# A change to a kernel

A Trainium2 kernel in raw Bass. Each change is traced through the code before it is run; then its result is given, and at the end why.

## The inputs

The reference program's inputs, by name, type and shape:

~~~text
x: float32 [3125, 256]
src: int32 [50000]
dst: int32 [50000]
edge_type_8: int32 [50000]
L0_gnn_Wqkv: float32 [256, 768]
L0_gnn_bqkv: float32 [768]
L0_gnn_ln_attn_g: float32 [256]
L0_gnn_ln_attn_b: float32 [256]
L0_gnn_ln_res_g: float32 [256]
L0_gnn_ln_res_b: float32 [256]
L0_gnn_W_in: float32 [256, 1024]
L0_gnn_b_in: float32 [1024]
L0_gnn_W_out: float32 [1024, 256]
L0_gnn_b_out: float32 [256]
L1_gnn_basis: float32 [4, 256, 256]
L1_gnn_comp: float32 [8, 4]
L1_gnn_loop_w: float32 [256, 256]
L1_gnn_h_bias: float32 [256]
L1_gnn_ln_gamma: float32 [256]
L1_gnn_ln_beta: float32 [256]
~~~

## The kernel

This version passes the check below. Parts that the changes do not touch are left out, as marked.

~~~python
import concourse.bass as bass
from concourse import mybir
from contextlib import ExitStack
FP32 = mybir.dt.float32
BF16 = mybir.dt.bfloat16
I32 = mybir.dt.int32
I16 = mybir.dt.int16
ALU = mybir.AluOpType
ACT = mybir.ActivationFunctionType
AX = mybir.AxisListType
RMAX = bass.bass_isa.ReduceOp.max
N, D = 3125, 256
E = 50000
H = 8
DH = D // H
FF = 4 * D
R, NB = 8, 4
EPS = 1e-5
SCALE = float(D) ** -0.5
P = 128
NBLK = -(-N // P)
NP = NBLK * P
LASTP = N - (NBLK - 1) * P
CH = 5
NCH = NBLK // CH
T = 8
PAIRS = T // 2
EP = 128
GE = EP * T
G = -(-E // GE)
# ... lines 31 to 33 left out
WIN = 128
# ... lines 35 to 37 left out
KW = D + H
AW = D + H
# ... lines 40 to 48 left out
    def did(self, ins):
        self.n += 1
        self.inside += 1
        return ins.then_inc(self.sem, 1)
# ... lines 53 to 59 left out
    def wait(self):
        self.eng.wait_ge(self.sem, self.base + self.n)
def program(nc, x, src, dst, edge_type, Wqkv, bqkv, ga, ba, gr, br, W_in, b_in, W_out, b_out,
# ... lines 63 to 70 left out
    h_all = nc.dram_tensor("h_all", (NP * R, D), FP32).ap()
    x_v = x[0:N - LASTP, :].rearrange("(b p) d -> p b d", p=P)
    ctx = ExitStack()
    with ctx:
        def sb(name, shape, dt=FP32):
            return ctx.enter_context(nc.sbuf_tensor(name, shape, dt))
        def sem(name):
            return ctx.enter_context(nc.semaphore(name))
        ps = ctx.enter_context(nc.psum_tensor("ps", [128, 8, 512], FP32))
        xs = sb("xs", [P, NBLK * D])
# ... lines 81 to 98 left out
        win = sb("win", [128, 2, FF])
# ... lines 100 to 105 left out
        rowb = sb("rowb", [P, 4, D])
# ... lines 107 to 121 left out
            def cut(shape, dt=FP32, parts=128):
                n = 1
                for s in shape:
                    n *= s
                words = n if dt in (FP32, I32) else (n + 1) // 2
                v = A[0:parts, at[0]:at[0] + words]
                at[0] += words
                assert at[0] <= AWORDS, at[0]
                if dt != FP32:
                    v = v.bitcast(dt)
                if len(shape) == 1:
                    return v
                names = "abcd"[:len(shape)]
                pat = "p (%s) -> p %s" % (" ".join(names), " ".join(names))
                return v.rearrange(pat, **{c: s for c, s in zip(names[1:], shape[1:])})
# ... lines 137 to 139 left out
        with nc.Block() as block:
            cut = carve()
            NST, NH, NK, NR = 6, 10, 4, 3
# ... lines 143 to 183 left out
            def _(sp):
# ... lines 185 to 254 left out
            def _(pool):
# ... lines 256 to 293 left out
            def _(act):
# ... lines 295 to 307 left out
                def relu(c, blocks):
                    act.wait_ge(st_ready, c + 1)
                    for b in blocks:
                        j = b % CH
                        nc.scalar.activation(x_block(hs, b), x_block(xs, b), ACT.Relu,
                                             bias=nm[:, j:j + 1], scale=rs[:, j:j + 1]).then_inc(h_ready, 1)
                def features(b):
                    act.wait_ge(hT_in_psum, b + 1)
                    if b >= 2:
                        act.wait_ge(qkv_ready, b - 1)
                    for k in range(2):
                        last = nc.scalar.activation(hT[:, b % 2, k, :], ps[:, b % 2, k * P:(k + 1) * P], ACT.Identity,
                                                    bias=cols[:, 1, k:k + 1], scale=cols[:, 0, k:k + 1])
                    last.then_inc(hT_ready, 1)
                def diagonals(r):
# ... lines 323 to 327 left out
                    for n in range(NB):
                        last = nc.scalar.activation(diag[:, r % 2, n, :], ident[:, :], ACT.Copy, scale=cmpb[:, r * NB + n:r * NB + n + 1])
# ... lines 330 to 386 left out
            def _(pe):
                def parts(w, k):
                    return ((2, 2 * D, w[:, k, 0::2, :]), (4, D, w[:, k, 1, :]))
                def turn(b):
                    pe.wait_ge(hn_ready, b + 1)
                    if b >= 2:
                        pe.wait_ge(hT_ready, b - 1)
                    for k in range(2):
                        last = nc.tensor.transpose(ps[:, b % 2, k * P:k * P + P], hn[:, b % NH, k * 128:k * 128 + 128], ident[:, :])
                    last.then_inc(hT_in_psum, 1)
                def project(b):
# ... lines 398 to 400 left out
                    for half in range(2):
                        for k in range(2):
                            bank, n, w = parts(wq, k)[half]
                            last = nc.tensor.matmul(ps[:, bank + b % 2, 0:n], hT[:, b % 2, k, :], w,
                                                    start=(k == 0), stop=(k == 1))
                    last.then_inc(qkv_ready, 1)
                def relation(r):
# ... lines 408 to 410 left out
                    for n in range(NB):
                        last = nc.tensor.matmul(ps[:, 6 + r % 2, :], diag[:, r % 2, n, :], base[:, n, :, :],
# ... lines 413 to 426 left out
            def _(dve):
# ... lines 428 to 466 left out
                def normalize(c):
                    lo, hi = of_chunk(c)
                    dve.wait_ge(dev_ready, H_COUNT[c])
                    own.did(nc.vector.reciprocal(rsb[:, lo:hi], rsb[:, lo:hi]))
                    own.wait()
                    for b in range(*CHUNKS[c]):
                        if b >= NH:
                            dve.wait_ge(hT_in_psum, b - NH + 1)
                        nc.vector.tensor_scalar(hn[:, b % NH, :], x_block(hs, b), mvb[:, b % CH, 0:1],
                                                rsb[:, b % CH:b % CH + 1], ALU.subtract, ALU.mult).then_inc(hn_ready, 1)
# ... lines 477 to 529 left out
                def relation(n):
# ... lines 531 to 533 left out
                    if m == 0:
                        dve.wait_ge(s_basis, 32)
                        nc.vector.tensor_scalar(w, base[:, 0, :, :], c, None, ALU.mult).then_inc(w_done, 1)
                    else:
                        dve.wait_ge(w_done, n)
                        nc.vector.scalar_tensor_tensor(out=w, in0=base[:, m, :, :], scalar=c, in1=w,
                                                       op0=ALU.mult, op1=ALU.add).then_inc(w_done, 1)
# ... lines 541 to 588 left out
                nc.vector.tensor_tensor(nbias[:, :], nmr[:, 0:1], nmr[:, 1:2], ALU.mult).then_inc(var_ready, 1)
# ... lines 590 to 596 left out
        HALF_ROOT = 0x5F3759DF - (1 << 22) - (1 << 31)
        def root(own, var, h, t, r):
            own.did(nc.vector.tensor_scalar(h, var, 0.5, 0.5 * EPS, ALU.mult, ALU.add))
            own.wait()
            own.did(nc.vector.tensor_scalar(t.bitcast(I32), h.bitcast(I32), 1, None, ALU.logical_shift_right))
            own.wait()
            own.did(nc.vector.tensor_scalar(r.bitcast(I32), t.bitcast(I32), -1.0, float(HALF_ROOT), ALU.mult, ALU.add))
            own.wait()
            for _ in range(3):
                own.did(nc.vector.scalar_tensor_tensor(out=t, in0=r, scalar=r, in1=h, op0=ALU.mult, op1=ALU.mult))
# ... lines 607 to 612 stand in the diff
        with nc.Block() as block:
            cut = carve()
            rowbuf = cut([2 * T, 2 * D + H])
# ... lines 616 to 623 left out
            yn = cut([2, D])
            yT = cut([2, 2, P])
            gT = cut([2, FF // 128, P])
            h1T = cut([2, 2, P])
            h1s = cut([2, D])
# ... lines 629 to 635 stand in the diff
            drow_in = [sem(f"dst_row_in{u}") for u in range(2)]
            row_in = [sem(f"rows_in{j}") for j in range(2 * PAIRS)]
# ... lines 638 to 644 left out
            yn_ready, y_turned, yT_ready = sem("yn_ready"), sem("y_turned"), sem("yT_ready")
            hid_psum, hid_ready, ff_psum, ff_taken = sem("hidden_psum"), sem("hidden_ready"), sem("ff_psum"), sem("ff_taken")
            st_ready, h1_ready, h1_turned, h1T_ready = sem("x2_statistics"), sem("h1_ready"), sem("h1_turned"), sem("h1T_ready")
            h1_kept, msg_psum, msg_taken, rel_zeroed = sem("h1_kept"), sem("msg_psum"), sem("msg_taken"), sem("rel_zeroed")
            msg_out = [sem(f"msg_out{n}") for n in range(2)]
            special_over = sem("special_over")
# ... lines 651 to 659 stand in the diff
                m = hid_of(v)
                return m - 1 if m else None
            def out_of(v):
                return (v - FIRST - 1) // 2 if v >= FIRST and v % 2 else None
            LASTV = G - 1
            LASTM = hid_of(LASTV)
            def x_of(m):
                return xs[:, m * D:(m + 1) * D]
            def h_of(m):
                return hs[:, m * D:(m + 1) * D]
# ... lines 670 to 746 left out
            def maxima_vector(dve):
                own = Steps(dve, sem("maxima_dve"))
                dve.sem_inc(msc_used, 1)
                with dve.Fori(0, G) as g:
# ... lines 751 to 755 left out
                    nc.vector.tensor_reduce(msc.rearrange("p h t -> p t h"), gk32.rearrange("p t (h d) -> p t h d", d=DH),
                                            AX.X, ALU.add).then_inc(msc_ready, 1)
# ... lines 758 to 807 left out
            def general_tensor(pe):
                with pe.Fori(0, G) as g:
                    with pe.Fori(0, NWIN - 1) as w:
                        pe.wait_ge(gind_ready, g * (NWIN - 1) + w + 1)
                        pe.nop(nofuse=True)
                        for t in range(T):
                            last = nc.tensor.matmul(ps[:, 0, 0:AW], gind[:, t, :], gv[:, t, :], start=(t == 0), stop=(t == T - 1))
                        last.then_inc(gsum_ready, 1)
            def general_vector(dve):
# ... lines 817 to 822 left out
                with dve.Fori(0, G) as g:
# ... lines 824 to 831 left out
                    nc.vector.tensor_tensor(gsc, gsc, gsh, ALU.subtract).then_inc(gsc_ready, 1)
# ... lines 833 to 840 left out
                    with dve.Fori(0, NWIN - 1) as w:
# ... lines 842 to 850 left out
                        nc.vector.tensor_tensor(a_w, a_w, ps[:, 0, 0:AW], ALU.add).then_inc(gacc_done, 1)
# ... lines 852 to 856 left out
            def _(sp):
# ... lines 858 to 866 left out
                def load_keys(v):
                    u = v % 2
                    w = window(v)
                    if v >= 2:
                        sp.wait_ge(k_ready, PAIRS * (v - 1))
# ... lines 872 to 887 left out
                    sp.wait_ge(att_out, 16 * stores)
                    sp.dma_start(sums[:, m % 2, :], att[m * P:(m + 1) * P, :]).then_inc(sums_in[m % 2], 16)
# ... lines 890 to 895 stand in the diff
                load_keys(1)
                sp.wait_ge(zeros, 1)
                for v in range(G):
# ... lines 899 to 902 left out
                    if v >= 1 and before(v - 1) is not None:
# ... lines 904 to 908 left out
                    if v + 1 < G and hid_of(v + 1) is not None:
                        load_block(hid_of(v + 1), v)
# ... lines 911 to 921 stand in the diff
                    with pool.If(flag(pool, IS_WIDE)):
                        maxima_gpsimd(pool)
# ... lines 924 to 927 left out
                def gather(v):
                    u = v % 2
                    for t in range(T):
                        if t % 2 == 0 and v >= 2:
                            pool.wait_ge(agg_done, PAIRS * (v - 2) + t // 2 + 1)
# ... lines 933 to 935 left out
                        ).then_inc(row_in[u * PAIRS + t // 2], 16)
                def residual(m):
# ... lines 938 to 940 left out
                    nc.gpsimd.tensor_tensor(x_of(m), x_of(m), h_of(m), ALU.add).then_inc(x_added, 1)
                    pool.wait_ge(x_added, m + 1)
                    nc.gpsimd.tensor_tensor(x_of(m), x_of(m), rowb[:, 0, :], ALU.add).then_inc(x_ready, 1)
                def shift_result(m):
                    pool.wait_ge(h1_ready, m + 1)
                    nc.gpsimd.tensor_tensor(x_of(m), x_of(m), rowb[:, 3, :], ALU.add)
                for v in range(G):
                    gather(v)
                    if out_of(v) is not None:
                        m = out_of(v)
                        residual(m)
                        if m >= 1:
# ... lines 953 to 960 stand in the diff
                    with act.If(flag(act, IS_WIDE)):
# ... lines 962 to 965 left out
                def take(v):
# ... lines 967 to 969 left out
                    nc.scalar.activation(osum[:, v % 2, :], ps[:, AGG, 0:AW], ACT.Copy).then_inc(osum_ready, 1)
                def indicators(v):
                    act.wait_ge(turn_ready, v + 1)
                    if v >= 2:
                        act.wait_ge(agg_done, PAIRS * (v - 1))
                    for half in range(2):
                        nc.scalar.activation(ind[:, v % 2, 4 * half:4 * half + 4, :],
                                             ps[:, TURN, half * 2 * WIN:(half + 1) * 2 * WIN].bitcast(BF16).rearrange("p (t w) -> p t w", w=WIN),
                                             ACT.Copy).then_inc(ind_ready, 1)
                def weights(v, j):
                    at = v % 2 * T + 2 * j
                    act.wait_ge(k_used, PAIRS * v + j + 1)
# ... lines 982 to 997 stand in the diff
                    act.wait_ge(st_ready, m + 1)
                    if m >= 2:
                        act.wait_ge(h1_kept, m - 1)
                    nc.scalar.activation(h1s[:, m % 2, :], x_of(m), ACT.Relu, bias=nf[:, m % 2, :], scale=rf[:, m % 2, :]).then_inc(h1_ready, 1)
                def keep_h1(m):
                    act.wait_ge(h1_ready, m + 1)
                    nc.scalar.activation(h_of(m), h1s[:, m % 2, :], ACT.Copy).then_inc(h1_kept, 1)
                def h1_features(m):
                    act.wait_ge(h1_turned, m + 1)
                    nc.scalar.activation(h1T[:, m % 2, :, :], ps[:, bank_x(m), 0:2 * P].rearrange("p (k n) -> p k n", k=2),
                                         ACT.Copy).then_inc(h1T_ready, 1)
                def keep_messages(m, c):
                    act.wait_ge(msg_psum, 4 * m + c + 1)
                    if c == 0 and m >= 2:
                        act.wait_ge(msg_out[m % 2], 16 * (m // 2))
                    nc.scalar.activation(msg[:, m % 2, c * 512:(c + 1) * 512], ps[:, (bank_y(m), bank_x(m))[c % 2], :],
                                         ACT.Copy).then_inc(msg_taken, 1)
                indicators(0)
                for v in range(G):
# ... lines 1017 to 1036 left out
                    if out is not None:
                        relu(out)
                    if hid is None:
                        weights(v, 3)
                    if hid is not None:
                        gelu(hid, 0)
                        gelu(hid, 1)
                    if out is not None:
                        h1_features(out)
                        keep_h1(out)
# ... lines 1047 to 1064 stand in the diff
                with pe.If(flag(pe, SPECIAL)):
                    with pe.If(flag(pe, IS_WIDE)):
# ... lines 1067 to 1070 left out
                def turn(v):
                    if v >= 1:
                        pe.wait_ge(ind_ready, 2 * v)
                    tiles = indT[:, v % 2, :].rearrange("p (e t) -> p t e", t=T)
                    for t in range(T):
                        last = nc.tensor.transpose(ps[:, TURN, t * WIN // 2:(t + 1) * WIN // 2].bitcast(BF16),
                                                   tiles[:, t, :], identb[:, :])
                    last.then_inc(turn_ready, 1)
                def keys(v, j):
# ... lines 1080 to 1083 left out
                    if PAIRS * v + j >= 2:
                        pe.wait_ge(k_used, PAIRS * v + j - 1)
                    tiles = indT[:, u, :].rearrange("p (e t) -> p t e", t=T)
                    for t in (2 * j, 2 * j + 1):
                        for c in range(3):
                            last = nc.tensor.matmul(ps[:, t % 4, 0:KW], tiles[:, t, :], kwin[:, u, c * KW:(c + 1) * KW],
                                                    start=(c == 0), stop=(c == 2))
                    last.then_inc(k_ready, 1)
                def add_up(v, j):
                    pe.wait_ge(w_ready, PAIRS * v + j + 1)
# ... lines 1094 to 1096 left out
                    for t in (2 * j, 2 * j + 1):
                        last = nc.tensor.matmul(ps[:, AGG, 0:AW], ind[:, v % 2, t, :], rowbuf[:, v % 2 * T + t, D:2 * D + H],
                                                start=(t == 0), stop=(v == 0 and t == T - 1))
                    last.then_inc(agg_done, 1)
                def carry(v):
                    if v == 0:
                        pe.wait_ge(agg_done, PAIRS)
                        pe.sem_inc(win_done, 1)
                        return
                    pe.wait_ge(osum_ready, v)
                    pe.wait_ge(car_ready, v)
# ... lines 1108 to 1126 stand in the diff
                    pe.wait_ge(hid_ready, 2 * m + 2)
                    for f in range(FF // 128):
                        last = nc.tensor.matmul(ps[:, bank_y(m), 0:D], gT[:, m % 2, f, :], wout[:, f, :],
                                                start=(f == 0), stop=(f == FF // 128 - 1))
                    last.then_inc(ff_psum, 1)
                def turn_h1(m):
                    pe.wait_ge(h1_ready, m + 1)
                    for k in range(2):
                        last = nc.tensor.transpose(ps[:, bank_x(m), k * P:(k + 1) * P], h1s[:, m % 2, k * 128:(k + 1) * 128], ident[:, :])
                    last.then_inc(h1_turned, 1)
                def message(m, c):
                    if c == 0:
                        pe.wait_ge(h1T_ready, m + 1)
                    if c >= 2:
                        pe.wait_ge(msg_taken, 4 * m + c - 1)
                    for k in range(2):
                        last = nc.tensor.matmul(ps[:, (bank_y(m), bank_x(m))[c % 2], :], h1T[:, m % 2, k, :], wrel[:, k, c * 512:(c + 1) * 512],
                                                start=(k == 0), stop=(k == 1))
                    last.then_inc(msg_psum, 1)
# ... lines 1146 to 1148 left out
                for v in range(G):
# ... lines 1150 to 1172 left out
                    if out is not None:
# ... lines 1174 to 1177 left out
                    if out is not None:
                        message(out, 0)
                    carry(v)
                    if out is not None:
# ... lines 1182 to 1191 stand in the diff
                    feed(m)
                for m in range(LASTM + 1, NBLK):
                    turn_h1(m)
                    for c in range(4):
                        message(m, c)
            @block.vector
            def _(dve):
# ... lines 1199 to 1206 left out
                mid = Steps(dve, sem("mid_dve"))
                def to_window(v):
                    u = v % 2
                    dve.wait_ge(drow_in[u], 16 * (v // 2) + 16)
                    if v >= 2:
                        dve.wait_ge(k_ready, PAIRS * (v - 1))
                    nc.vector.tensor_scalar(indT[:, u, :], drow[:, u, :], wnode[:, v:v + 1], None,
                                            ALU.is_equal).then_inc(indT_ready, 1)
                def shift(j, reduced):
                    bank = 2 * (j % 2)
                    dve.wait_ge(own.sem, reduced)
                    nc.vector.tensor_tensor(sco[:, 2 * j:2 * j + 2, :], sco[:, 2 * j:2 * j + 2, :],
                                            ps[:, bank:bank + 2, D:KW], ALU.subtract).then_inc(k_used, 1)
                def weigh(v, j):
                    dve.wait_ge(exp_done, PAIRS * v + j + 1)
# ... lines 1222 to 1224 left out
                    nc.vector.tensor_tensor(vals, vals, b[:, :, 2 * D:2 * D + H].unsqueeze(3).broadcast_to([EP, 2, H, DH]),
                                            ALU.mult).then_inc(w_ready, 1)
                def prepare(m):
                    s_m = sums[:, m % 2, :]
                    dve.wait_ge(sums_in[m % 2], 16 * (m // 2) + 16)
                    mid.did(nc.vector.tensor_scalar(rec, s_m[:, D:AW], TINY, None, ALU.max))
                    mid.wait()
                    mid.did(nc.vector.reciprocal(rec, rec))
                    mid.wait()
                    s_h = s_m[:, 0:D].rearrange("p (h d) -> p h d", d=DH)
                    mid.did(nc.vector.tensor_tensor(s_h, s_h, rec.unsqueeze(2).broadcast_to([P, H, DH]), ALU.mult))
                    mid.wait()
                    nc.vector.tensor_tensor(h_of(m), h_of(m), s_m[:, 0:D], ALU.add).then_inc(x1_ready, 1)
                    dve.wait_ge(x1_ready, m + 1)
                    dve.nop(nofuse=True)
# ... lines 1240 to 1252 stand in the diff
                    nc.vector.tensor_tensor(x_of(m), x_of(m), ps[:, bank_y(m), 0:D], ALU.add).then_inc(ff_taken, 1)
                    dve.wait_ge(ff_taken, m + 1)
                    dve.nop(nofuse=True)
                    mid.did(nc.vector.bn_stats(stf, x_of(m)))
                    mid.wait()
                    dve.nop(nofuse=True)
                    mid.did(nc.vector.bn_aggr(mvf, stf))
                def scale_of(m):
                    mid.wait()
# ... lines 1262 to 1264 left out
                    nc.vector.scalar_tensor_tensor(out=nf[:, m % 2, :], in0=mvf[:, 0:1], scalar=-1.0, in1=rf[:, m % 2, :],
                                                   op0=ALU.mult, op1=ALU.mult).then_inc(st_ready, 1)
                to_window(0)
                nc.vector.memset(zero, 0.0).then_inc(zeros, 1)
                for v in range(G):
                    hid, out = hid_of(v), out_of(v)
                    u = v % 2
                    for j in range(PAIRS):
                        b = rowbuf[:, u * T + 2 * j:u * T + 2 * j + 2, :]
                        dve.wait_ge(row_in[u * PAIRS + j], 32 * (v // 2) + 32)
                        dve.wait_ge(k_ready, PAIRS * v + j + 1)
# ... lines 1276 to 1290 left out
                        if hid is not None and j == 0:
                            prepare(hid)
                        if hid is not None and j == 1:
                            normalize(hid)
                        if out is not None and j == 1:
                            statistics(out)
                        if out is not None and j == 2:
                            scale_of(out)
                weigh(LASTV, 3)
                statistics(LASTM)
# ... lines 1301 to 1307 stand in the diff
        with nc.Block() as block:
# ... lines 1309 to 1320 stand in the diff
            dl = cut([2, T])
            car = cut([2, WIN])
            osum = cut([2, D])
            row_in = [sem(f"messages_in{j}") for j in range(2 * PAIRS)]
            dl_ready, ind_ready, car_ready, agg_done = sem("dl_ready"), sem("ind1_ready"), sem("car1_ready"), sem("summed1")
            win_done, osum_ready, rel_out = sem("window1_done"), sem("osum1_ready"), sem("rel_out")
            h1c_ready, h1t_psum, h1T_ready = sem("h1_copied"), sem("h1_turned1"), sem("h1T1_ready")
            rel_in = [sem(f"rel_rows_in{n}") for n in range(2)]
            loop_psum, z_ready, g_ready = sem("loop_psum"), sem("z_ready"), sem("gelu_ready")
            o_ready, out_sem = sem("result_ready"), [sem(f"result_out{n}") for n in range(2)]
            general_over = sem("general_over")
            cut = carve()
            erow = cut([T, D])
# ... lines 1334 to 1344 left out
            def general1_gpsimd(pool):
                nc.gpsimd.iota(wi_e, pattern=[[WIN, NWIN]], base=0, channel_multiplier=0).then_inc(g_table, 1)
                with pool.Fori(0, G) as g:
                    pool.wait_ge(grow_used, g + G + 2)
                    pool.nop(nofuse=True)
                    nc.gpsimd.tensor_copy(ei, typs[:, bass.ds(g * T, T)]).then_inc(gi_ready, 1)
                    pool.wait_ge(gi_ready, g + 2 * G + 1)
                    pool.nop(nofuse=True)
                    for t in range(T):
                        pool.indirect_dma_start(
                            out=erow[:, t, :], out_offset=None, in_=h_all,
                            in_offset=bass.IndirectOffsetOnAxis(ap=ei[:, t:t + 1], axis=0)).then_inc(grow_in, 16)
            def general1_tensor(pe):
                with pe.Fori(0, G) as g:
                    pe.wait_ge(grow_in, 16 * T * g + 16 * T + 32 * T * G)
                    pe.nop(nofuse=True)
                    with pe.Fori(0, NWIN - 1) as w:
                        pe.wait_ge(gind_ready, g * (NWIN - 1) + w + 1 + VISITS)
                        pe.nop(nofuse=True)
                        for t in range(T):
                            last = nc.tensor.matmul(ps[:, 0, 0:D], eind[:, t, :], erow[:, t, :], start=(t == 0), stop=(t == T - 1))
                        last.then_inc(gsum_ready, 1)
            def general1_vector(dve):
# ... lines 1368 to 1372 left out
                with dve.Fori(0, G) as g:
# ... lines 1374 to 1378 left out
                    with dve.Fori(0, NWIN - 1) as w:
                        each.loop(g * (NWIN - 1) + w, T)
                        for t in range(T):
                            each.did(nc.vector.tensor_scalar(eind[:, t, :], iotaj[:, :], wst_e[:, bass.ds(w, 1)], edl[:, t:t + 1],
                                                             ALU.add, ALU.is_equal))
# ... lines 1384 to 1387 left out
                        dve.nop(nofuse=True)
                        nc.vector.tensor_tensor(a_w, a_w, ps[:, 0, 0:D], ALU.add).then_inc(gacc_done, 1)
                        dve.wait_ge(gacc_done, g * (NWIN - 1) + w + 1 + VISITS)
                        dve.nop(nofuse=True)
                each.end(G * (NWIN - 1))
# ... lines 1393 to 1398 stand in the diff
                    general1_sync(sp)
                    sp.sem_inc(general_over, 1)
# ... lines 1401 to 1406 left out
                def load_block(m, stores):
                    if m >= 2:
                        sp.wait_ge(z_ready, m - 1)
                    sp.wait_ge(rel_out, 16 * stores)
                    sp.dma_start(zin[:, m % 2, :], rel[m * P:(m + 1) * P, :]).then_inc(rel_in[m % 2], 16)
                def store_block(m):
                    rows = P if m < NBLK - 1 else LASTP
                    sp.wait_ge(o_ready, m + 1)
                    sp.dma_start(out[m * P:m * P + rows, :], outb[0:rows, m % 2, :]).then_inc(out_sem[m % 2], 16)
                for v in range(G):
                    store(v)
                    if v + 1 < G and block_of(v + 1) is not None:
                        load_block(block_of(v + 1), v)
                    if block_of(v) is not None and block_of(v) >= 1:
# ... lines 1421 to 1428 stand in the diff
            def _(pool):
                with pool.If(flag(pool, GENERAL)):
                    general1_gpsimd(pool)
                    pool.wait_ge(general_over, 1)
                for v in range(G):
                    u = v % 2
                    for t in range(T):
                        if t % 2 == 0 and v >= 2:
                            pool.wait_ge(agg_done, PAIRS * (v - 2) + t // 2 + 1)
                        pool.indirect_dma_start(
                            out=rowbuf[:, u * T + t, :], out_offset=None, in_=h_all,
                            in_offset=bass.IndirectOffsetOnAxis(ap=typs[:, v * T + t:v * T + t + 1], axis=0)
                        ).then_inc(row_in[u * PAIRS + t // 2], 16)
            @block.scalar
            def _(act):
                with act.If(flag(act, GENERAL)):
                    act.wait_ge(general_over, 1)
                def take(v):
                    act.wait_ge(win_done, v + 1)
                    if v >= 2:
# ... lines 1449 to 1469 stand in the diff
                with pe.If(flag(pe, GENERAL)):
# ... lines 1471 to 1482 stand in the diff
                    last.then_inc(loop_psum, 1)
                def add_up(v):
# ... lines 1485 to 1488 left out
                    for t in range(T):
                        if t % 2 == 0:
                            pe.wait_ge(row_in[u * PAIRS + t // 2], 32 * (v // 2) + 32)
                        last = nc.tensor.matmul(ps[:, 6 + u, 0:D], ind[:, u, t, :], rowbuf[:, u * T + t, :],
                                                start=(t == 0), stop=(v == 0 and t == T - 1))
                        if t % 2:
                            last.then_inc(agg_done, 1)
                def carry(v):
                    if v == 0:
                        pe.wait_ge(agg_done, PAIRS)
# ... lines 1499 to 1502 left out
                    nc.tensor.matmul(ps[:, 6 + v % 2, 0:D], car[:, v % 2, :], osum[:, 1 - v % 2, :],
                                     start=False, stop=True).then_inc(win_done, 1)
                for v in range(G):
                    m = block_of(v)
                    if m is not None:
# ... lines 1508 to 1518 stand in the diff
                    general1_vector(dve)
                    dve.wait_ge(general_over, 1)
                own = Steps(dve, sem("edge1_dve"))
                def indicators(v):
# ... lines 1523 to 1525 left out
                    nc.vector.tensor_scalar(dl[:, u, :], dstf[:, v * T:(v + 1) * T], wst[:, v:v + 1], None,
                                            ALU.subtract).then_inc(dl_ready, 1)
# ... lines 1528 to 1531 left out
                    for t in range(T):
                        last = nc.vector.tensor_scalar(ind[:, u, t, :], iotaj[:, :], dl[:, u, t:t + 1], None, ALU.is_equal)
# ... lines 1534 to 1577 stand in the diff
def kernel(**inputs):
    import numpy as _np
# ... lines 1580 to 1592 left out
~~~

## The check

Each version is built for the chip and then run in the instruction-level simulator with its race detector on. The run must end, and the outputs must be finite and agree with the reference within bounds. A version can fail by a data race, a semaphore race, a deadlock, NaN or inf, wrong values, a read of memory that it has not written, or a refusal by the build. The simulator fills memory that was never written with NaN and refuses most reads of bytes that still belong to an earlier tile.

## Change 1, to the kernel above

~~~diff
--- before.py
+++ after.py
@@ -607,6 +607,23 @@
                 own.wait()
                 own.did(nc.vector.scalar_tensor_tensor(out=r, in0=t, scalar=1.5, in1=r, op0=ALU.subtract, op1=ALU.mult))
                 own.wait()
+        def roots(own, blocks):
+            for var, h, t, r in blocks:
+                own.did(nc.vector.tensor_scalar(h, var, 0.5, 0.5 * EPS, ALU.mult, ALU.add))
+            own.wait()
+            for var, h, t, r in blocks:
+                own.did(nc.vector.tensor_scalar(t.bitcast(I32), h.bitcast(I32), 1, None, ALU.logical_shift_right))
+            own.wait()
+            for var, h, t, r in blocks:
+                own.did(nc.vector.tensor_scalar(r.bitcast(I32), t.bitcast(I32), -1.0, float(HALF_ROOT), ALU.mult, ALU.add))
+            own.wait()
+            for _ in range(3):
+                for var, h, t, r in blocks:
+                    own.did(nc.vector.scalar_tensor_tensor(out=t, in0=r, scalar=r, in1=h, op0=ALU.mult, op1=ALU.mult))
+                own.wait()
+                for var, h, t, r in blocks:
+                    own.did(nc.vector.scalar_tensor_tensor(out=r, in0=t, scalar=1.5, in1=r, op0=ALU.subtract, op1=ALU.mult))
+                own.wait()
         def flag(eng, n):
             return eng.value_load(trips[0:1, n:n + 1], min_val=0, max_val=1)
         GENERAL, IS_WIDE, SPECIAL = 0, 1, 2
@@ -629,7 +646,7 @@
             msg = cut([2, R * D])
             zero = cut([D])
             rec = cut([H])
-            stp, mvp, vp, tp, rp = cut([6]), cut([2]), cut([1]), cut([1]), cut([1])
+            stp, mvp, vp, tp, rp = cut([6]), cut([2, 2]), cut([2, 1]), cut([2, 1]), cut([2, 1])
             stf, mvf, vf, tf, rf, nf = cut([6]), cut([2]), cut([1]), cut([1]), cut([2, 1]), cut([2, 1])
             k_ready, k_used = sem("key_rows_ready"), sem("scores_ready")
             kwin_in = [sem(f"key_window_in{u}") for u in range(2)]
@@ -651,9 +668,11 @@
             hall_v = h_all.rearrange("(n r) d -> n (r d)", r=R)
             TURN, AGG = 4, 5
             def bank_x(m):
-                return 6 if m < NBLK - 1 else 1
+                return 6 if m <= LASTM else 3 if m % 2 else 1
             def bank_y(m):
-                return 7 if m < NBLK - 1 else 0
+                return 7 if m <= LASTM else 2 if m % 2 else 0
+            def rows_of(m):
+                return P if m < NBLK - 1 else LASTP
             def hid_of(v):
                 return (v - FIRST) // 2 if v >= FIRST and v % 2 == 0 else None
             def before(v):
@@ -890,6 +909,12 @@
                 def store_messages(m):
                     sp.wait_ge(msg_taken, 4 * m + 4)
                     sp.dma_start(hall_v[m * P:(m + 1) * P, :], msg[:, m % 2, :]).then_inc(msg_out[m % 2], 16)
+                def store_quarters(m):
+                    n = rows_of(m)
+                    for c in range(4):
+                        sp.wait_ge(msg_taken, 4 * m + c + 1)
+                        sp.dma_start(hall_v[m * P:m * P + n, c * 512:(c + 1) * 512],
+                                     msg[0:n, m % 2, c * 512:(c + 1) * 512]).then_inc(msg_out[m % 2], 16)
                 load_dst(0)
                 load_keys(0)
                 load_dst(1)
@@ -911,11 +936,13 @@
                 store(LASTV)
                 for m in range(LASTM + 1, NBLK):
                     load_block(m, G)
-                for m in range(LASTM - 1, NBLK):
+                for m in range(LASTM - 1, LASTM + 1):
                     store_messages(m)
+                for m in range(LASTM + 1, NBLK):
+                    store_quarters(m)
                 sp.wait_ge(rel_zeroed, 16 * (NPAD // P))
                 for n in range(2):
-                    sp.wait_ge(msg_out[n], 16 * len(range(n, NBLK, 2)))
+                    sp.wait_ge(msg_out[n], 16 * len(range(n, LASTM + 1, 2)) + 64 * len(range(LASTM + 2 - (LASTM + n + 1) % 2, NBLK, 2)))
             @block.gpsimd
             def _(pool):
                 with pool.If(flag(pool, SPECIAL)):
@@ -953,8 +980,8 @@
                             shift_result(m - 1)
                 for m in range(LASTM, NBLK):
                     residual(m)
-                    shift_result(m - 1)
-                shift_result(NBLK - 1)
+                for m in range(LASTM - 1, NBLK):
+                    shift_result(m)
             @block.scalar
             def _(act):
                 with act.If(flag(act, SPECIAL)):
@@ -982,16 +1009,18 @@
                     nc.scalar.activation(rowbuf[:, at:at + 2, 2 * D:2 * D + H], sco[:, 2 * j:2 * j + 2, :], ACT.Exp,
                                          bias=nbias[:, :], scale=SCALE).then_inc(exp_done, 1)
                 def y_features(m):
+                    n = rows_of(m)
                     act.wait_ge(y_turned, m + 1)
                     for k in range(2):
-                        last = nc.scalar.activation(yT[:, m % 2, k, :], ps[:, bank_x(m), k * P:(k + 1) * P], ACT.Identity,
+                        last = nc.scalar.activation(yT[:, m % 2, k, 0:n], ps[:, bank_x(m), k * P:k * P + n], ACT.Identity,
                                                     bias=cols[:, 3, k:k + 1], scale=cols[:, 2, k:k + 1])
                     last.then_inc(yT_ready, 1)
                 def gelu(m, half):
                     act.wait_ge(hid_psum, 2 * m + half + 1)
                     for n in range(4):
                         f = 4 * half + n
-                        last = nc.scalar.activation(gT[:, m % 2, f, :], ps[:, (bank_y(m), bank_x(m))[half], n * P:(n + 1) * P], ACT.Gelu,
+                        wide_m = rows_of(m)
+                        last = nc.scalar.activation(gT[:, m % 2, f, 0:wide_m], ps[:, (bank_y(m), bank_x(m))[half], n * P:n * P + wide_m], ACT.Gelu,
                                                     bias=bin_[:, f:f + 1])
                     last.then_inc(hid_ready, 1)
                 def relu(m):
@@ -1047,18 +1076,22 @@
                 take(LASTV)
                 relu(LASTM)
                 h1_features(LASTM)
-                for c in range(4):
-                    keep_messages(LASTM, c)
-                keep_h1(LASTM)
+                keep_messages(LASTM, 0)
+                keep_messages(LASTM, 1)
                 for m in range(LASTM + 1, NBLK):
                     y_features(m)
+                keep_messages(LASTM, 2)
+                keep_messages(LASTM, 3)
+                for m in range(LASTM + 1, NBLK):
                     gelu(m, 0)
                     gelu(m, 1)
                 for m in range(LASTM + 1, NBLK):
                     relu(m)
                     h1_features(m)
+                for m in range(LASTM + 1, NBLK):
                     for c in range(4):
                         keep_messages(m, c)
+                for m in range(LASTM, NBLK):
                     keep_h1(m)
             @block.tensor
             def _(pe):
@@ -1108,19 +1141,22 @@
                     nc.tensor.matmul(ps[:, AGG, 0:AW], car[:, v % 2, :], osum[:, 1 - v % 2, :], start=False, stop=True).then_inc(win_done, 1)
                 def turn_y(m):
                     pe.wait_ge(yn_ready, m + 1)
-                    if m >= 1:
-                        pe.wait_ge(msg_taken, 4 * min(m, LASTM + 1))
+                    if 1 <= m <= LASTM:
+                        pe.wait_ge(msg_taken, 4 * m)
+                    if m > LASTM:
+                        pe.wait_ge(k_used, PAIRS * G)
                     for k in range(2):
                         last = nc.tensor.transpose(ps[:, bank_x(m), k * P:(k + 1) * P], yn[:, m % 2, k * 128:(k + 1) * 128], ident[:, :])
                     last.then_inc(y_turned, 1)
                 def hidden(m, half):
                     if half == 0:
                         pe.wait_ge(yT_ready, m + 1)
+                    wide_m = rows_of(m)
                     for n in range(4):
                         f = 4 * half + n
                         for k in range(2):
-                            last = nc.tensor.matmul(ps[:, (bank_y(m), bank_x(m))[half], n * P:(n + 1) * P],
-                                                    win[:, k, f * 128:(f + 1) * 128], yT[:, m % 2, k, :],
+                            last = nc.tensor.matmul(ps[:, (bank_y(m), bank_x(m))[half], n * P:n * P + wide_m],
+                                                    win[:, k, f * 128:(f + 1) * 128], yT[:, m % 2, k, 0:wide_m],
                                                     start=(k == 0), stop=(k == 1))
                     last.then_inc(hid_psum, 1)
                 def feed(m):
@@ -1182,10 +1218,13 @@
                         message(out, 1)
                 feed(LASTM)
                 turn_h1(LASTM)
-                for c in range(4):
-                    message(LASTM, c)
+                message(LASTM, 0)
+                message(LASTM, 1)
                 for m in range(LASTM + 1, NBLK):
                     turn_y(m)
+                message(LASTM, 2)
+                message(LASTM, 3)
+                for m in range(LASTM + 1, NBLK):
                     hidden(m, 0)
                     hidden(m, 1)
                 for m in range(LASTM + 1, NBLK):
@@ -1240,13 +1279,15 @@
                     mid.did(nc.vector.bn_stats(stp, h_of(m)))
                     mid.wait()
                     dve.nop(nofuse=True)
-                    mid.did(nc.vector.bn_aggr(mvp, stp))
-                def normalize(m):
+                    mid.did(nc.vector.bn_aggr(mvp[:, m % 2, :], stp))
+                def normalize(*blocks):
                     mid.wait()
-                    root(mid, mvp[:, 1:2], vp, tp, rp)
-                    if m >= 2:
-                        dve.wait_ge(y_turned, m - 1)
-                    nc.vector.tensor_scalar(yn[:, m % 2, :], h_of(m), mvp[:, 0:1], rp, ALU.subtract, ALU.mult).then_inc(yn_ready, 1)
+                    roots(mid, [(mvp[:, m % 2, 1:2], vp[:, m % 2, :], tp[:, m % 2, :], rp[:, m % 2, :]) for m in blocks])
+                    for m in blocks:
+                        if m >= 2:
+                            dve.wait_ge(y_turned, m - 1)
+                        nc.vector.tensor_scalar(yn[:, m % 2, :], h_of(m), mvp[:, m % 2, 0:1], rp[:, m % 2, :],
+                                                ALU.subtract, ALU.mult).then_inc(yn_ready, 1)
                 def statistics(m):
                     dve.wait_ge(ff_psum, m + 1)
                     dve.wait_ge(x_ready, m + 1)
@@ -1301,7 +1342,7 @@
                 scale_of(LASTM)
                 for m in range(LASTM + 1, NBLK):
                     prepare(m)
-                    normalize(m)
+                normalize(*range(LASTM + 1, NBLK))
                 for m in range(LASTM + 1, NBLK):
                     statistics(m)
                     scale_of(m)
@@ -1309,12 +1350,12 @@
             cut = carve()
             h1c = cut([D])
             h1T = cut([2, P])
-            hz = cut([D])
+            hz = cut([3, D])
             zin = cut([2, D])
-            z = cut([D])
-            zst = cut([6])
-            zmv = cut([2])
-            vv = cut([4])
+            z = cut([2, D])
+            zst = cut([2, 6])
+            zmv = cut([2, 2])
+            vv = cut([2, 4])
             outb = cut([2, D])
             rowbuf = cut([2 * T, D])
             ind = cut([2, T, WIN])
@@ -1393,6 +1434,12 @@
                 own.end(G)
             def block_of(v):
                 return (v - FIRST) // 2 if v >= FIRST and v % 2 == 0 else None
+            EARLY = {G - 2 - 2 * (NBLK - 1 - m): m for m in range(LASTM + 1, NBLK)}
+            def loop_of(v):
+                return EARLY[v] if v in EARLY else block_of(v)
+            LOOPS = [loop_of(v) for v in range(G) if loop_of(v) is not None]
+            def nth(m):
+                return LOOPS.index(m)
             @block.sync
             def _(sp):
                 with sp.If(flag(sp, GENERAL)):
@@ -1421,8 +1468,8 @@
                         store_block(block_of(v) - 1)
                 for m in range(LASTM + 1, NBLK):
                     load_block(m, G)
-                    store_block(m - 1)
-                store_block(NBLK - 1)
+                for m in range(LASTM, NBLK):
+                    store_block(m)
                 for n in range(2):
                     sp.wait_ge(out_sem[n], 16 * len(range(n, NBLK, 2)))
             @block.gpsimd
@@ -1449,21 +1496,22 @@
                         act.wait_ge(rel_out, 16 * (v - 1))
                     nc.scalar.activation(osum[:, v % 2, :], ps[:, 6 + v % 2, 0:D], ACT.Copy).then_inc(osum_ready, 1)
                 def features(m):
-                    act.wait_ge(h1t_psum, 2 * m + 2)
+                    act.wait_ge(h1t_psum, 2 * nth(m) + 2)
                     nc.scalar.activation(h1T, ps[:, 0, 0:2 * P].rearrange("p (k n) -> p k n", k=2),
                                          ACT.Copy).then_inc(h1T_ready, 1)
                 def gelu(m):
                     act.wait_ge(z_ready, m + 1)
-                    nc.scalar.activation(z, z, ACT.Gelu).then_inc(g_ready, 1)
+                    nc.scalar.activation(z[:, m % 2, :], z[:, m % 2, :], ACT.Gelu).then_inc(g_ready, 1)
                 for v in range(G):
                     m = block_of(v)
                     if m is not None:
                         features(m)
                     take(v)
+                    if v in EARLY:
+                        features(EARLY[v])
                     if m is not None:
                         gelu(m)
                 for m in range(LASTM + 1, NBLK):
-                    features(m)
                     gelu(m)
             @block.tensor
             def _(pe):
@@ -1471,12 +1519,12 @@
                     general1_tensor(pe)
                     pe.wait_ge(general_over, 1)
                 def turn(m):
-                    pe.wait_ge(h1c_ready, m + 1)
+                    pe.wait_ge(h1c_ready, nth(m) + 1)
                     for k in range(2):
                         nc.tensor.transpose(ps[:, 0, k * P:k * P + P], h1c[:, k * 128:k * 128 + 128],
                                             ident[0:P, 0:P]).then_inc(h1t_psum, 1)
                 def loop_part(m):
-                    pe.wait_ge(h1T_ready, m + 1)
+                    pe.wait_ge(h1T_ready, nth(m) + 1)
                     for k in range(2):
                         last = nc.tensor.matmul(ps[0:P, 1, 0:D], h1T[:, k, :], wloop[:, k, :],
                                                 start=(k == 0), stop=(k == 1))
@@ -1508,11 +1556,10 @@
                         turn(m)
                     add_up(v)
                     carry(v)
-                    if m is not None:
-                        loop_part(m)
-                for m in range(LASTM + 1, NBLK):
-                    turn(m)
-                    loop_part(m)
+                    if v in EARLY:
+                        turn(EARLY[v])
+                    if loop_of(v) is not None:
+                        loop_part(loop_of(v))
             @block.vector
             def _(dve):
                 with dve.If(flag(dve, GENERAL)):
@@ -1534,44 +1581,57 @@
                     last.then_inc(ind_ready, 1)
                 def copy_h1(m):
                     nc.vector.tensor_copy(h1c, hs[:, m * D:(m + 1) * D]).then_inc(h1c_ready, 1)
+                def loop_sum(m):
+                    h_m = hz[:, m % 3, :]
+                    dve.wait_ge(loop_psum, nth(m) + 1)
+                    own.did(nc.vector.tensor_tensor(h_m, ps[0:P, 1, 0:D], rowb[:, 1, :], ALU.add))
+                    own.wait()
+                    own.did(nc.vector.tensor_tensor(h_m, h_m, h1c, ALU.add))
+                    own.wait()
                 def combine(m):
-                    dve.wait_ge(loop_psum, m + 1)
-                    own.did(nc.vector.tensor_tensor(hz, ps[0:P, 1, 0:D], rowb[:, 1, :], ALU.add))
-                    own.wait()
-                    own.did(nc.vector.tensor_tensor(hz, hz, h1c, ALU.add))
-                    own.wait()
                     dve.wait_ge(rel_in[m % 2], 16 * (m // 2) + 16)
-                    nc.vector.tensor_tensor(z, zin[:, m % 2, :], hz, ALU.add).then_inc(z_ready, 1)
-                def finish(m):
-                    dve.wait_ge(g_ready, m + 1)
+                    nc.vector.tensor_tensor(z[:, m % 2, :], zin[:, m % 2, :], hz[:, m % 3, :], ALU.add).then_inc(z_ready, 1)
+                def finish(*blocks):
+                    for m in blocks:
+                        dve.wait_ge(g_ready, m + 1)
+                        dve.nop(nofuse=True)
+                        own.did(nc.vector.bn_stats(zst[:, m % 2, :], z[:, m % 2, :]))
+                    own.wait()
                     dve.nop(nofuse=True)
-                    own.did(nc.vector.bn_stats(zst, z))
-                    own.wait()
-                    dve.nop(nofuse=True)
-                    own.did(nc.vector.bn_aggr(zmv, zst))
-                    own.wait()
-                    root(own, zmv[:, 1:2], vv[:, 0:1], vv[:, 1:2], vv[:, 2:3])
-                    own.did(nc.vector.tensor_scalar(z, z, zmv[:, 0:1], vv[:, 2:3], ALU.subtract, ALU.mult))
-                    own.wait()
-                    own.did(nc.vector.tensor_tensor(z, z, rowb[:, 2, :], ALU.mult))
-                    own.wait()
-                    if m >= 2:
-                        dve.wait_ge(out_sem[m % 2], 16 * (m // 2))
-                    nc.vector.tensor_tensor(outb[:, m % 2, :], z, xs[:, m * D:(m + 1) * D], ALU.add).then_inc(o_ready, 1)
+                    for m in blocks:
+                        own.did(nc.vector.bn_aggr(zmv[:, m % 2, :], zst[:, m % 2, :]))
+                    own.wait()
+                    roots(own, [(zmv[:, m % 2, 1:2], vv[:, m % 2, 0:1], vv[:, m % 2, 1:2], vv[:, m % 2, 2:3]) for m in blocks])
+                    for m in blocks:
+                        own.did(nc.vector.tensor_scalar(z[:, m % 2, :], z[:, m % 2, :], zmv[:, m % 2, 0:1], vv[:, m % 2, 2:3],
+                                                        ALU.subtract, ALU.mult))
+                    own.wait()
+                    for m in blocks:
+                        own.did(nc.vector.tensor_tensor(z[:, m % 2, :], z[:, m % 2, :], rowb[:, 2, :], ALU.mult))
+                    own.wait()
+                    for m in blocks:
+                        if m >= 2:
+                            dve.wait_ge(out_sem[m % 2], 16 * (m // 2))
+                        nc.vector.tensor_tensor(outb[:, m % 2, :], z[:, m % 2, :], xs[:, m * D:(m + 1) * D], ALU.add).then_inc(o_ready, 1)
                 for v in range(G):
                     m = block_of(v)
+                    if v - 1 in EARLY:
+                        loop_sum(EARLY[v - 1])
                     if m is not None:
                         copy_h1(m)
                     indicators(v)
                     if v % 2 and v > FIRST:
+                        loop_sum(block_of(v - 1))
+                        if v in EARLY:
+                            copy_h1(EARLY[v])
                         combine(block_of(v - 1))
                         finish(block_of(v - 1))
+                loop_sum(LASTM)
                 combine(LASTM)
                 finish(LASTM)
                 for m in range(LASTM + 1, NBLK):
-                    copy_h1(m)
                     combine(m)
-                    finish(m)
+                finish(*range(LASTM + 1, NBLK))
 _INS = ['x', 'src', 'dst', 'edge_type_8', 'L0_gnn_Wqkv', 'L0_gnn_bqkv', 'L0_gnn_ln_attn_g', 'L0_gnn_ln_attn_b',
         'L0_gnn_ln_res_g', 'L0_gnn_ln_res_b', 'L0_gnn_W_in', 'L0_gnn_b_in', 'L0_gnn_W_out', 'L0_gnn_b_out',
         'L1_gnn_basis', 'L1_gnn_comp', 'L1_gnn_loop_w', 'L1_gnn_h_bias', 'L1_gnn_ln_gamma', 'L1_gnn_ln_beta']
~~~

### Trace

**Step 1. Diff hunks in order.**
- `roots`: the `root` sequence over a list of blocks, one wait per phase.
- `mvp`, `vp`, `tp`, `rp`: two slots each.
- `bank_x`/`bank_y`: tail blocks (m > LASTM) use banks 3/2 (odd m) or 1/0 (even m). `rows_of` gives 128, or 53 for the last block.
- SP: `store_quarters`, four stores per tail block into `msg_out`; the final wait count is new.
- GPSIMD: tail `residual`s first, then `shift_result`s.
- ACT: `y_features` and `gelu` limited to `rows_of(m)` columns. The tail is reordered: `keep_messages(LASTM, ·)` split, `relu`/`h1_features` grouped, every `keep_h1` moved to the end.
- PE: `turn_y` waits change, `hidden` is narrowed, `message(LASTM, 2..3)` come after the `turn_y`s.
- DVE: `normalize(*blocks)`; the tail prepares all blocks and then normalizes them.
- Third Block: `hz` 3 slots; `z`, `zst`, `zmv`, `vv` 2 slots; `EARLY`, `loop_of`, `nth`; loop parts of the tail blocks run early; `finish(*blocks)`.

**Step 2. Constants.** NBLK = 25, LASTP = 3125 - 3072 = 53, G = 49, LASTV = 48. `FIRST` is in a left-out line. `hid_of(48)` must be a number; with `FIRST` even, LASTM = 24 - FIRST/2. The old `4 * min(m, LASTM + 1)` only matters if a block beyond LASTM + 1 exists, and the new odd/even tail banks serve two tail blocks. Two-slot `mvp` in `normalize(*range(LASTM + 1, NBLK))` holds at most two. This points to FIRST = 4, LASTM = 22, tail blocks 23 and 24. The numbers below use that.

**Step 3. `roots`, `mvp`.** Does `prepare(24)` overwrite `stp` while `bn_aggr` of 23 reads it? `prepare(24)` has three `mid.wait()` calls before `bn_stats`, and the first covers that `bn_aggr`. `mvp[:, 1, :]` and `mvp[:, 0, :]` are separate. The `yn` waits are `y_turned` ≥ 22 and ≥ 23, from turns 21 and 22, both already issued on PE.

**Step 4. Banks.** Do `turn_y(23)` in bank 3 and `turn_y(24)` in bank 1 meet key rows? Keys use banks 0 to 3, and `k_used` ≥ 196 comes with the last `shift`, which itself waits on the reductions through `own.sem`. Messages of 22 stay in banks 7 and 6, so the dropped `msg_taken` wait is not needed for the tail turns. The last reader of `yT[:, 1]` is `hidden(21)`, before `turn_y(23)` on PE; the Trainium skill's TensorE page states that matmuls complete in program order. Closed.

**Step 5. Narrow last block.** `gelu(24, ·)` reads exactly the 53 columns that `hidden` writes. `feed(24)` reads all 128 columns of `gT[:, 0]`; the rest were written for block 22, so those bytes have been written. `h_all` rows past node 3124 are no longer written; whether padding edges index them is in left-out lines.

**Step 6. `msg_out`.** n = 0: 12 stores plus `range(23, 25, 2)`, 1 entry, gives 192 + 64. n = 1: 11 stores plus `range(24, 25, 2)`, 1 entry, gives 176 + 64. The starting parities are swapped but the lengths match the real totals (block 24 on 0, block 23 on 1). Correct.

**Step 7. ACT tail, in order.** `relu(22)`, `h1_features(22)`, `keep_messages(22, 0..1)`, `y_features(23)`, `y_features(24)`, `keep_messages(22, 2..3)`, `gelu(23)`, `gelu(24)`, `relu(23)`, `h1_features(23)`, `relu(24)`, `h1_features(24)`, `keep_messages(23, ·)`, `keep_messages(24, ·)`, `keep_h1(22)`, `keep_h1(23)`, `keep_h1(24)`.

Up to `gelu`: PE issues `message(22, 0)`, `message(22, 1)`, both turns, then `message(22, 2)`, which needs `msg_taken` ≥ 89. `keep_messages(22, 0)` supplies it before `y_features(23)` waits. No cycle there.

**Step 8. Who feeds `h1_kept`?** `relu` has `if m >= 2: act.wait_ge(h1_kept, m - 1)`. The printed increment is in `keep_h1`. In the main loop `out_of(v)` reaches (47 - 5)//2 = 21, so `keep_h1(0..21)` give 22. `relu(23)` wants 22 and proceeds. `relu(24)` wants 23, which is `keep_h1(22)`. The removed `keep_h1(LASTM)` used to stand before the tail; it now stands behind `relu(24)` on the same instruction stream. ACT waits for an increment that only its own later instruction makes. The stream never advances.

**Step 9. Does the result depend on FIRST?** In general the loop gives LASTM increments, and `relu(LASTM + 2)` wants LASTM + 1. Any tail of two or more blocks stops there. A tail of one block would escape, which Step 2 makes unlikely.

**Step 10. PE against ACT, apart from `h1_kept`.** The PE tail still runs, per m, `turn_h1(m)` and then four `message(m, c)`. `message(23, 2)` waits `msg_taken` ≥ 93, from `keep_messages(23, 0)`. On ACT that stands behind `h1_features(24)`, which waits `h1_turned` ≥ 25, from `turn_h1(24)`. On PE that stands behind `message(23, 2)`. This is a second cycle, closed even if `h1_kept` were satisfied.

**Step 11. Third Block, briefly.** `EARLY` = {45: 23, 47: 24}; LOOPS ends 20, 23, 21, 24, 22, so `nth` is 21 for 23, 22 for 21, 23 for 24, 24 for 22. DVE copies in that order: `copy_h1(23)` at v = 45 after `loop_sum(20)`, `copy_h1(21)` at v = 46 after `loop_sum(23)`, and so on. `h1c` is single but each sum finishes before the next copy. `hz` slots 22 % 3 = 1, 23 % 3 = 2, 24 % 3 = 0; slot 2 held 20, and `loop_sum(23)` at v = 46 follows `combine(20)` at v = 45. Block 21 uses slot 0 and is combined at v = 47, before `loop_sum(24)` at v = 48. No fault found here, and this part lies behind the stall.

**Step 12. Weighing.** Steps 8 and 10 are cycles on every schedule with two tail blocks, and both occur before the third Block starts. The `h_all` padding question would only matter later. Nothing earlier in the second Block showed a race. The forecast is a deadlock with ACT at `relu(24)`; the remaining doubt is the unseen `FIRST`.

Verdict before the run: it deadlocks (chance of passing: 3 in 100).

### Result

The version deadlocked.

~~~text
DeadlockException: Deadlock detected!
simulate(): machine quiescent with 43 timeline(s) still parked — deadlock:
  core 0 I-10683: parked on SemWait { wait: SyncWait { sync_type: semaphore, id: 195, ant_name: Some("msg_taken"), wait_mode: sem_ge_imm, wait_value: Some(93), wait_reg: None }, receive_overhead_ns: 29 }
  core 0 I-14534: parked on SemWait { wait: SyncWait { sync_type: semaphore, id: 97, ant_name: Some("barrier_Pool_Activation_PE_DVE_SP_release"), wait_mode: sem_ge_imm, wait_value: Some(1), wait_reg: None }, receive_overhead_ns: 11 }
[cut]
~~~

## Trying a fix

Step 10 found it: `msg_taken` at 93 in the first parked line is `message(23, 2)`, 4·23 + 2 − 1. Step 8's `h1_kept` wait, not among the lines shown, needs its own cure. A repair must issue both `turn_h1` before the messages and `keep_h1(LASTM)` before `relu(24)`.

~~~diff
--- before.py
+++ after.py
@@ -1086,4 +1086,5 @@
                     gelu(m, 0)
                     gelu(m, 1)
+                keep_h1(LASTM)
                 for m in range(LASTM + 1, NBLK):
                     relu(m)
@@ -1092,5 +1093,5 @@
                     for c in range(4):
                         keep_messages(m, c)
-                for m in range(LASTM, NBLK):
+                for m in range(LASTM + 1, NBLK):
                     keep_h1(m)
             @block.tensor
@@ -1232,4 +1233,5 @@
                 for m in range(LASTM + 1, NBLK):
                     turn_h1(m)
+                for m in range(LASTM + 1, NBLK):
                     for c in range(4):
                         message(m, c)
~~~

`relu(24)` then finds 23 in `h1_kept`, and `turn_h1(24)` needs no message of block 23. It writes bank 1, while those messages use banks 2 and 3, so the new order adds no bank conflict. `h1T` and `h1s` have a slot for each of the two blocks. The third Block now runs for the first time; its counts agree on paper. The rows of `h_all` past node 3124, if a padding edge names one, are the main doubt. Chance of passing: 84 in 100.

The patched version failed with a data race.

~~~text
RaceCondition: Single-core race (core 0)
WRITE(arena) without proper synchronization with prior op READ(arena) which is DVE instruction #2767, but this WRITE is only synchronized with DVE instructions through #2766.
Prior Instruction I-19764 : DVE TensorTensor wait:S[result_out0]>=176 out=[dt.float32@arena_set+2328:[[25600, 128], [1, 256]]] in=[dt.float32@arena_set+1792:[[25600, 128], [1, 256]], dt.float32@xs_set+5632:[[6400, 128], [1, 256]]] op=AluOpType.add  update:S[result_ready]++1
Current Instruction I-19768 : DVE TensorTensor wait:S[rel_rows_in0]>=208 out=[dt.float32@arena_set+1792:[[25600, 128], [1, 256]]] in=[dt.float32@arena_set+1280:[[25600, 128], [1, 256]], dt.float32@arena_set+512:[[25600, 128], [1, 256]]] op=AluOpType.add  update:S[z_ready]++1
~~~

### A second try, on top of the first

The deadlock is gone: this race lies in the tail of the third Block, which the stall hid. The prior op reads `xs` at 5632 = 22·256 and writes `outb`, so it is the last add of `finish(22)`, reading `z[:, 0, :]` at arena 1792. The current op waits for 208 = 16·12 + 16 and writes the same slot: `combine(24)`. Only `combine(23)` stands between them, and neither combine waits for DVE's own work; the last `own.wait()` precedes the add. Before the change `combine` held the two `own.did` sums, whose waits covered it; moving them into `loop_sum` left the tail bare. `combine(m)` has to wait until `finish(m - 2)` has read its slot, which `o_ready` at m - 1 says. In `combine` that wait covers every use of the slot and keeps `loop_sum` early.

~~~diff
--- before.py
+++ after.py
@@ -1592,4 +1592,6 @@
                     own.wait()
                 def combine(m):
+                    if m >= 2:
+                        dve.wait_ge(o_ready, m - 1)
                     dve.wait_ge(rel_in[m % 2], 16 * (m // 2) + 16)
                     nc.vector.tensor_tensor(z[:, m % 2, :], zin[:, m % 2, :], hz[:, m % 3, :], ALU.add).then_inc(z_ready, 1)
~~~

`combine(24)` waits for 23 in `o_ready`, the increment of the racing add. Every such wait names a finish already issued on DVE: `finish(m - 2)` precedes `combine(m)` in the loop and in the tail, so no cycle arises. Later increments come from the same queue, after the counted ones. `hz`, `zst`, `zmv` and `vv` are reused only behind own waits. What remains is the two-block `finish` and, at the end, the unwritten padding rows of `h_all`. Chance of passing: 88 in 100.

The patched version passed the check.

The pass shows that the two changes of order and the added wait are together enough; it does not test each alone, and no chip ran the patched version. The patch cures both reported faults. `message(23, 0)` now waits behind `turn_h1(24)`, giving up that overlap, and `keep_h1(22)` is no longer in ACT's last group. "is `message(23, 2)`" is too definite: `store_quarters(23)` waits for 93 too, at c = 0. Nor does the parked 93 single out Step 10's cycle, since the cycle of Step 8 also holds back `keep_messages(23, 0)`. "must issue both `turn_h1`" is false: `keep_messages(23, ·)` before `h1_features(24)` also breaks that cycle.

## Why change 1 failed

An increment that stands behind a wait on the same stream cannot meet that wait; the rule follows from the code. Before the change `keep_h1(LASTM)` stood ahead of the tail, and ACT took `relu`, `h1_features` and `keep_messages` block by block, as PE did.

The race has its own rule: for two instructions on DVE, where the later one does not itself read the slot that it rewrites (as here), the check accepts a rewrite of a slot that the earlier one read only when a wait or an explicit drain covers the slot's last read. The `own.wait()` calls inside the old `combine` supplied it. The runs do not show that a chip would overwrite the slot before that earlier read on the same engine; for the race, the last patch is shown only to satisfy the check.

A chip would hang on the deadlock too. The Trainium skill's TensorE page gives ScalarE a strict FIFO queue, and its hang guide lists unsatisfiable semaphore waits as a cause.

The trace in hindsight. The forecast was right, and Steps 8 and 10 decided it. Both cycles are real, and the patched version has neither.

Step 2 inferred `FIRST` = 4, whose own line is left out, from printed lines; the reported 93 agrees with block 23 being the first tail block, and the race's offsets and counts fit 22 and 24.

Step 11 found no fault in the third Block, but it did not check the tail's reuse of a slot of `z`, which raced once the run got that far. On Step 5's padding question, the pass shows no failure from the unwritten rows of `h_all` in this check; it does not show which rows the left-out lines index, nor that the general path, behind its flag, was run.

To carry over. When per-block loops on one engine are split or regrouped, recount each semaphore wait against the increments issued before it on that same stream, and interleave the new order with the order of the engine at the other end. Then look for slots whose reuse was covered only by waits that the regrouping moved away.
